# Reordering of the per-batch attention pipeline on the Pool, Activation and Tensor engines

A Trainium2 kernel in raw Bass, reviewed for correctness before it was run.

## The reference

~~~python
import numpy as np
import jax
import jax.numpy as jnp
def _softmax(x, axis=-1):
    return jax.nn.softmax(x, axis=axis)
def _gelu(x):
    return jax.nn.gelu(x, approximate=True)
def _silu(x):
    return jax.nn.silu(x)
def _sigmoid(x):
    return jax.nn.sigmoid(x)
def _layernorm(x, axis=-1, eps=1e-05):
    m = jnp.mean(x, axis=axis, keepdims=True)
    v = jnp.var(x, axis=axis, keepdims=True)
    return (x - m) / jnp.sqrt(v + eps)
def _scatter_add(tgt, idx, src, axis=0):
    return tgt.at[idx].add(src)
def _segment_sum(src, seg, n):
    return jax.ops.segment_sum(src, seg, n)
kernel_name = 'mk_adaln_d1_jaxref_r8_c929d4'
def setup_inputs(seed: int=0):
    np.random.seed(seed)
    _w = jnp.asarray
    def _L0_attn_setup():
        import jax, jax.numpy as jnp
        import numpy as np
        import math
        EMBED = 128
        HEADS = 16
        HEAD_DIM = EMBED // HEADS
        HIDDEN = 512
        NUM_BUCKETS = 32
        MAX_DISTANCE = 128
        LN_EPS = 1e-06
        KQ_EPS = 1e-06
        def _rms_norm(xs, weight):
            xf = xs.astype(jnp.float32)
            var = jnp.mean(jnp.square(xf), axis=-1, keepdims=True)
            ys = xs * jax.lax.rsqrt(var + LN_EPS) * weight
            return ys.astype(xs.dtype)
        def _normalize_kq(kq):
            ss = jnp.sum(jnp.square(kq), axis=-1, keepdims=True)
            return kq * jax.lax.rsqrt(ss + KQ_EPS)
        def _rel_position_bucket(rp):
            rp = -jnp.minimum(rp, 0)
            max_exact = NUM_BUCKETS // 2
            is_small = rp < max_exact
            safe = jnp.maximum(rp, 1).astype(jnp.float32)
            large = max_exact + (jnp.log(safe / max_exact) / math.log(MAX_DISTANCE / max_exact) * (NUM_BUCKETS - max_exact)).astype(jnp.int32)
            large = jnp.minimum(large, NUM_BUCKETS - 1)
            return jnp.where(is_small, rp, large)
        key = jax.random.key(seed)
        ks = jax.random.split(key, 8)
        B, S = (2, 256)
        w = 0.02
        return {'x': jax.random.normal(ks[0], (B, S, EMBED), dtype=jnp.float32), 'ln1_w': jnp.ones((EMBED,), jnp.float32), 'Wq': jax.random.normal(ks[1], (EMBED, EMBED), jnp.float32) * w, 'Wk': jax.random.normal(ks[2], (EMBED, EMBED), jnp.float32) * w, 'Wv': jax.random.normal(ks[3], (EMBED, EMBED), jnp.float32) * w, 'rel_bias': jax.random.normal(ks[4], (NUM_BUCKETS, HEADS), jnp.float32) * w, 'scale': jnp.ones((HEADS,), jnp.float32), 'Wo': jax.random.normal(ks[5], (EMBED, EMBED), jnp.float32) * w, 'ln2_w': jnp.ones((EMBED,), jnp.float32), 'W1': jax.random.normal(ks[6], (EMBED, HIDDEN), jnp.float32) * w, 'W2': jax.random.normal(ks[7], (HIDDEN, EMBED), jnp.float32) * w}
    _L0_attn_in = _L0_attn_setup()
    def _L0_ffn_setup():
        import jax, jax.numpy as jnp
        import numpy as np
        E = 32
        K = 4
        H = 128
        I = 96
        ROUTED_SCALING_FACTOR = 1.0
        key = jax.random.key(seed)
        k0, k1, k2, k3, k4, k5 = jax.random.split(key, 6)
        return {'hidden_states': jax.random.normal(k0, (1, 256, H), jnp.float32), 'gate_w': jax.random.normal(k1, (E, H), jnp.float32) * 0.02, 'w1': jax.random.normal(k2, (E, H, I), jnp.float32) * 0.02, 'w3': jax.random.normal(k3, (E, H, I), jnp.float32) * 0.02, 'w2': jax.random.normal(k4, (E, I, H), jnp.float32) * 0.02, 'e_bias': jax.random.normal(k5, (E,), jnp.float32) * 0.02}
    _L0_ffn_in = _L0_ffn_setup()
    _L0_c = _w((lambda *s: np.random.randn(*s).astype(np.float32) * 0.05)(16, 128))
    _L0_wmod = _w((lambda *s: np.random.randn(*s).astype(np.float32) * 0.05)(128, 6 * 128) * 128 ** (-0.5))
    _d = {'L0_attn_x': _L0_attn_in['x'], 'L0_attn_ln1_w': _L0_attn_in['ln1_w'], 'L0_attn_Wq': _L0_attn_in['Wq'], 'L0_attn_Wk': _L0_attn_in['Wk'], 'L0_attn_Wv': _L0_attn_in['Wv'], 'L0_attn_rel_bias': _L0_attn_in['rel_bias'], 'L0_attn_scale': _L0_attn_in['scale'], 'L0_attn_Wo': _L0_attn_in['Wo'], 'L0_attn_ln2_w': _L0_attn_in['ln2_w'], 'L0_attn_W1': _L0_attn_in['W1'], 'L0_attn_W2': _L0_attn_in['W2'], 'L0_ffn_gate_w': _L0_ffn_in['gate_w'], 'L0_ffn_w1': _L0_ffn_in['w1'], 'L0_ffn_w3': _L0_ffn_in['w3'], 'L0_ffn_w2': _L0_ffn_in['w2'], 'L0_ffn_e_bias': _L0_ffn_in['e_bias'], 'L0_c': _L0_c, 'L0_wmod': _L0_wmod}
    _x0 = _d['L0_attn_x']
    _d['L0_attn_x'] = jax.random.normal(jax.random.fold_in(jax.random.key(seed), 1), (16, 256, 128), dtype=_x0.dtype)
    del _x0
    return _d
def reference(L0_attn_x, L0_attn_ln1_w, L0_attn_Wq, L0_attn_Wk, L0_attn_Wv, L0_attn_rel_bias, L0_attn_scale, L0_attn_Wo, L0_attn_ln2_w, L0_attn_W1, L0_attn_W2, L0_ffn_gate_w, L0_ffn_w1, L0_ffn_w3, L0_ffn_w2, L0_ffn_e_bias, L0_c, L0_wmod):
    def _L0_attn_ref(x, ln1_w, Wq, Wk, Wv, rel_bias, scale, Wo, ln2_w, W1, W2):
        import jax, jax.numpy as jnp
        import numpy as np
        import math
        EMBED = 128
        HEADS = 16
        HEAD_DIM = EMBED // HEADS
        HIDDEN = 512
        NUM_BUCKETS = 32
        MAX_DISTANCE = 128
        LN_EPS = 1e-06
        KQ_EPS = 1e-06
        def _rms_norm(xs, weight):
            xf = xs.astype(jnp.float32)
            var = jnp.mean(jnp.square(xf), axis=-1, keepdims=True)
            ys = xs * jax.lax.rsqrt(var + LN_EPS) * weight
            return ys.astype(xs.dtype)
        def _normalize_kq(kq):
            ss = jnp.sum(jnp.square(kq), axis=-1, keepdims=True)
            return kq * jax.lax.rsqrt(ss + KQ_EPS)
        def _rel_position_bucket(rp):
            rp = -jnp.minimum(rp, 0)
            max_exact = NUM_BUCKETS // 2
            is_small = rp < max_exact
            safe = jnp.maximum(rp, 1).astype(jnp.float32)
            large = max_exact + (jnp.log(safe / max_exact) / math.log(MAX_DISTANCE / max_exact) * (NUM_BUCKETS - max_exact)).astype(jnp.int32)
            large = jnp.minimum(large, NUM_BUCKETS - 1)
            return jnp.where(is_small, rp, large)
        B, S, E = x.shape
        xn = _rms_norm(x, ln1_w)
        q = (xn @ Wq).reshape(B, S, HEADS, HEAD_DIM)
        k = (xn @ Wk).reshape(B, S, HEADS, HEAD_DIM)
        v = (xn @ Wv).reshape(B, S, HEADS, HEAD_DIM)
        q = _normalize_kq(q)
        k = _normalize_kq(k)
        pos = jnp.arange(S, dtype=jnp.int32)
        bucket = _rel_position_bucket(pos[None, :] - pos[:, None])
        bias = rel_bias[bucket]
        bias = jnp.transpose(bias, (2, 0, 1))[None]
        attn = jnp.einsum('bqhd,bkhd->bhqk', q, k) + bias
        attn = attn * scale[None, :, None, None]
        causal = pos[None, :] - pos[:, None] < 0
        attn = jnp.where(causal[None, None], attn, -1000000.0)
        attn = jax.nn.softmax(attn, axis=-1)
        y = jnp.einsum('bhqk,bkhd->bqhd', attn, v).reshape(B, S, E)
        y = y @ Wo + x
        z = _rms_norm(y, ln2_w)
        z = jax.nn.relu(z @ W1) @ W2
        return z + y
    def _L0_ffn_ref(hidden_states, gate_w, w1, w3, w2, e_bias):
        import jax, jax.numpy as jnp
        import numpy as np
        E = 32
        K = 4
        H = 128
        I = 96
        ROUTED_SCALING_FACTOR = 1.0
        orig_shape = hidden_states.shape
        x = hidden_states.reshape(-1, orig_shape[-1])
        T = x.shape[0]
        router_logits = x @ gate_w.T
        scores = jax.nn.sigmoid(router_logits.astype(jnp.float32))
        _, topk_ids = jax.lax.top_k(scores + e_bias[None, :], K)
        topk_w = jnp.take_along_axis(scores, topk_ids, axis=1)
        topk_w = topk_w / jnp.sum(topk_w, axis=1, keepdims=True)
        combine = jnp.zeros((T, E), jnp.float32).at[jnp.arange(T)[:, None], topk_ids].add(topk_w)
        g = jnp.einsum('th,ehi->tei', x, w1)
        u = jnp.einsum('th,ehi->tei', x, w3)
        a = jax.nn.silu(g) * u * combine[:, :, None].astype(x.dtype)
        out = jnp.einsum('tei,eih->th', a, w2)
        out = out * ROUTED_SCALING_FACTOR
        return out.reshape(orig_shape)
    x = L0_attn_x
    mod = (_silu(L0_c) @ L0_wmod).reshape(L0_c.shape[0], 6, 1, -1)
    sa, ca, ga, sb, cb, gb = (mod[:, 0], mod[:, 1], mod[:, 2], mod[:, 3], mod[:, 4], mod[:, 5])
    ga = (2 * (ga >= 0) - 1) * jnp.maximum(jnp.abs(ga), 0.25)
    gb = (2 * (gb >= 0) - 1) * jnp.maximum(jnp.abs(gb), 0.25)
    h = _layernorm(x, axis=-1) * (1 + ca) + sa
    x = x + ga * _L0_attn_ref(h, L0_attn_ln1_w, L0_attn_Wq, L0_attn_Wk, L0_attn_Wv, L0_attn_rel_bias, L0_attn_scale, L0_attn_Wo, L0_attn_ln2_w, L0_attn_W1, L0_attn_W2)
    h = _layernorm(x, axis=-1) * (1 + cb) + sb
    x = x + gb * _L0_ffn_ref(h, L0_ffn_gate_w, L0_ffn_w1, L0_ffn_w3, L0_ffn_w2, L0_ffn_e_bias)
    return x
_drawn_inputs = setup_inputs
def setup_inputs(seed=0):
    import zlib
    import numpy as np
    out = dict(_drawn_inputs(seed))
    spreads = {'L0_attn_ln1_w': (1.0, 0.6), 'L0_attn_scale': (1.0, 0.6), 'L0_attn_ln2_w': (1.0, 0.6)}
    factors = {'L0_attn_Wq': 8.0,
     'L0_attn_Wk': 8.0,
     'L0_attn_Wv': 8.0,
     'L0_attn_rel_bias': 8.0,
     'L0_attn_Wo': 8.0,
     'L0_attn_W1': 3.719,
     'L0_attn_W2': 3.129,
     'L0_ffn_gate_w': 8.0,
     'L0_ffn_w1': 8.0,
     'L0_ffn_w3': 8.0,
     'L0_ffn_w2': 8.0,
     'L0_ffn_e_bias': 8.0}
    for name, (base, spread) in spreads.items():
        noise = np.random.default_rng([zlib.crc32(name.encode()), seed]).standard_normal(out[name].shape)
        drawn = base * np.exp(spread * noise) if base else spread * noise
        out[name] = jnp.asarray(drawn.astype(out[name].dtype))
    for name, factor in factors.items():
        out[name] = (out[name] * factor).astype(out[name].dtype)
    return out
~~~

## The kernel before

This version passed the check below.

Parts that the change does not touch are left out, as marked.

~~~python
from contextlib import ExitStack
import numpy as np
import concourse.bass as bass
from concourse import mybir
ALU = mybir.AluOpType
ACT = mybir.ActivationFunctionType
F32 = mybir.dt.float32
BF16 = mybir.dt.bfloat16
I32 = mybir.dt.int32
U32 = mybir.dt.uint32
AX_X = mybir.AxisListType.X
RMAX = bass.bass_isa.ReduceOp.max
P = 128
NB, SEQ, D = 16, 256, 128
TPB = SEQ // P
NT = NB * TPB
H, HD = 16, 8
HID = 512
NBUCKET, MAXDIST = 32, 128
NE, TOPK, INNER = 32, 4, 96
LN_EPS, RMS_EPS, KQ_EPS = 1e-5, 1e-6, 1e-6
MASKED = -1e30
SAFE = 80.0
RL = 3 * P
UNITS = H // 2
HW = SEQ + P
UW = 2 * HW
QH = 4
DW = 144
YROWS = NT * P * TOPK
REGION = NB * SEQ + P
DUMMY = NE * REGION
XTILES = NT * TOPK + NE
XG = 4
SLOTS = 64
LIVES = YROWS // (SLOTS * P)
YGROUP = 4
XSTEPS = XTILES // XG
GROUP = 4
NPAIR = NB // 2
S_A, S_B = 0, 2
PRE, CTX = 4, 6
# ... lines 43 to 53 left out
def build(nc, x, ln1_w, Wq, Wk, Wv, rel_bias, scale, Wo, ln2_w, W1, W2, gate_w, w1, w3, w2, e_bias, c, wmod,
          onehot, out):
    ctx = ExitStack()
    with ctx:
        def sb(name, shape, dt=F32):
            return ctx.enter_context(nc.sbuf_tensor(name, shape, dt))
        def sem(name):
            return ctx.enter_context(nc.semaphore(name))
        def dram(name, shape):
            return nc.dram_tensor(name, shape, F32, kind="Internal").ap()
# ... lines 64 to 97 left out
        X = sb("X", [P, NT, D])
        YQ = sb("YQ", [P, NT * D + GROUP * TPB * TOPK * DW])
        Y = YQ[:, 0:NT * D].rearrange("p (n d) -> p n d", d=D)
        BIAS = sb("BIAS", [P, UNITS, UW])
# ... lines 102 to 110 left out
        XH = sb("XH", [P, TPB, D])
        hT = [sb(f"hT{i}", [P, SEQ]) for i in range(2)]
        HB = [sb(f"HB{i}", [P, TPB, D]) for i in range(2)]
        ssq = [sb(f"ssq{i}", [P, TPB]) for i in range(2)]
        hsq = sb("hsq", [P, TPB, D])
        QKN = sb("QKN", [P, 2 * TPB * P])
        QKR = sb("QKR", [P, 2 * TPB * P])
        sq = QKR
        RAW = [sb(f"RAW{i}", [P, TPB, 3 * D]) for i in range(2)]
        head_of = sb("head_of", [P, H])
        hmask = sb("hmask", [P, QH])
        QKT = YQ[:, NT * D:]
        QM = [QKT[:, i * (QH + 1) * SEQ:i * (QH + 1) * SEQ + QH * SEQ].rearrange("p (j t) -> p j t", j=QH)
              for i in range(2)]
        KT = [QKT[:, i * (QH + 1) * SEQ + QH * SEQ:(i + 1) * (QH + 1) * SEQ] for i in range(2)]
        V = [sb(f"V{i}", [P, TPB, H, 32]) for i in range(2)]
        NARG = 2 * TPB * H + TPB
# ... lines 128 to 132 left out
        L = [sb(f"L{i}", [P, UW]) for i in range(2)]
        LM = sb("LM", [P, UW])
        PR = [sb(f"PR{i}", [P, UW]) for i in range(4)]
        YT = sb("YT", [P, H // 4, SEQ])
        rden = sb("rden", [P, TPB, H])
        YN = sb("YN", [P, TPB, D])
        YNT = sb("YNT", [P, SEQ])
        raw_flat = [RAW[i][:, :, :].rearrange("p t d -> p (t d)") for i in range(2)]
        mT = [raw_flat[i][:, 0:SEQ] for i in range(2)]
        YS = [raw_flat[i][:, SEQ:SEQ + TPB * D].rearrange("p (t d) -> p t d", t=TPB) for i in range(2)]
# ... lines 143 to 150 left out
        ROWS = [f.rearrange("p (t k w) -> p t k w", t=TPB, k=TOPK) for f in h2_flat]
# ... lines 152 to 158 left out
        OH = [sb(f"OH{i}", [P, TPB, TOPK, NE], BF16) for i in range(2)]
        OHT = sb("OHT", [P, TPB, TOPK, NE])
# ... lines 161 to 198 left out
        G = [f[:, i * TPB * TOPK * D:(i + 1) * TPB * TOPK * D].rearrange("p (t k d) -> p t k d", t=TPB, k=TOPK)
# ... lines 200 to 204 left out
        PS = ctx.enter_context(nc.psum_tensor("PS", [P, 8, 512], F32))
# ... lines 206 to 381 left out
        def _(pool):
# ... lines 383 to 399 left out
            pool.iota(iota_e[:, :], [[1, NE]], base=0, channel_multiplier=0, allow_small_or_imprecise_dtypes=True)
            pool.iota(tile_no[:, :], [[P, 2]], base=0, channel_multiplier=1, allow_small_or_imprecise_dtypes=True)
            pool.iota(place_no[:, :], [[P * TPB * TOPK, NB], [1, TPB * TOPK]], base=0, channel_multiplier=TPB * TOPK,
                      allow_small_or_imprecise_dtypes=True)
            for j, first in enumerate((YGROUP - 1, YGROUP + 2 * XG)):
                pool.iota(group_no[:, j:j + 1], [[0, 1]], base=first, channel_multiplier=YGROUP,
                          allow_small_or_imprecise_dtypes=True)
            pool.memset(zero[:, :], 0.0)
            pool.memset(yidx[:, :].bitcast(F32), 0.0)
            pool.wait_ge(s["sc_dve"], 2)
            pool.memset(QKT, 0.0)
            pool.memset(V[0][:, :, :, :], 0.0)
            pool.wait_ge(s["md_dve"], 1)
            pool.memset(pad_row[:, :], 0.0).then_inc(s["zero_ready"], 1)
            st(pool.memset(V[1][:, :, :, :], 0.0))
            st.wait()
            for v in V:
                last = pool.memset(v[:, :, :, HD:HD + 1], 1.0)
            last.then_inc(s["pool_c"], 1)
            nqk = 2 * TPB * H
            STEPS_N = 15
            def scale_h(b, par):
                pool.wait_ge(s["xh_ready"], b + 1)
                settle(pool)
                pool.tensor_tensor(HB[par][:, :, :], XH[:, :, :], moda[:, bass.ds(b, 1), 1, :].to_broadcast([P, TPB, D]),
                                   ALU.mult).then_inc(s["h_scaled"], 1)
            def shift_h(b, par):
                pool.wait_ge(s["h_scaled"], b + 1)
                settle(pool)
                pool.tensor_tensor(HB[par][:, :, :], HB[par][:, :, :],
                                   moda[:, bass.ds(b, 1), 0, :].to_broadcast([P, TPB, D]), ALU.add).then_inc(s["h_ready"], 1)
            def keep_h(b, par):
                pool.wait_ge(s["h_ready"], b + 1)
                settle(pool)
                pool.tensor_copy(tok(Y, b, 0, TPB), HB[par][:, :, :]).then_inc(s["h_kept"], 1)
            def h_rows(b, par):
                if b >= 2:
                    pool.wait_ge(s["hT_ready"], b - 1)
                    settle(pool)
                scale_h(b, par)
                shift_h(b, par)
                keep_h(b, par)
            def squares(b, par):
                pool.wait_ge(s["raw_done"], b + 1)
                settle(pool)
                qk = RAW[par][:, :, 0:2 * D].rearrange("p t (q d) -> p t q d", q=2)
                pool.tensor_tensor(sq[:, :].rearrange("p (q t d) -> p t q d", q=2, t=TPB), qk, qk,
                                   ALU.mult).then_inc(s["sq_done"], 1)
            def norms(b, hb=None, par=None):
                step = Steps(pool, "pool_n", alone=True)
                step.at = (b - 1) * STEPS_N
                pool.wait_ge(s["ss_ready"], b + 1)
                settle(pool)
                step(pool.tensor_scalar(em[:, :], arg[:, nqk:], KQ_EPS, None, ALU.mult))
                step.wait()
                step(pool.tensor_tensor(arg[:, 0:nqk].rearrange("p (q t h) -> p q t h", q=2, t=TPB),
                                        nt1[:, 0:nqk].rearrange("p (q t h) -> p q t h", q=2, t=TPB),
                                        em[:, :].unsqueeze(1).unsqueeze(3).to_broadcast([P, 2, TPB, H]), ALU.add))
                step.wait()
                step(pool.tensor_scalar(rs[:, :].bitcast(I32), arg[:, :].bitcast(I32), -0.5, float(0x5f3759df),
                                        ALU.mult, ALU.add))
                for i in range(3):
                    step.wait()
                    step(pool.tensor_tensor(nt1[:, :], rs[:, :], rs[:, :], ALU.mult))
                    if hb is not None and i == 0:
                        scale_h(hb, par)
                    step.wait()
                    step(pool.tensor_tensor(nt2[:, :], nt1[:, :], arg[:, :], ALU.mult))
                    if hb is not None and i == 1:
                        shift_h(hb, par)
                    step.wait()
                    step(pool.tensor_scalar(nt1[:, :], nt2[:, :], -0.5, 1.5, ALU.mult, ALU.add))
                    if hb is not None and i == 2:
                        keep_h(hb, par)
                    step.wait()
                    last = step(pool.tensor_tensor(rs[:, :], rs[:, :], nt1[:, :], ALU.mult))
                step.wait()
                pool.sem_inc(s["rs_done"], 1)
                assert step.n == STEPS_N, step.n
            def values(b, par):
                pool.wait_ge(s["rs_done"], b + 1)
                if not at(b, 0):
                    pool.wait_ge(s["pv_done"], (b - 1) * 4 + 2)
                settle(pool)
                for t in range(TPB):
                    last = pool.tensor_scalar(V[par][:, t, :, 0:HD].rearrange("p (g c) d -> p c g d", c=QH),
                                              RAW[par][:, t, 2 * D:3 * D].rearrange("p (c g d) -> p c g d", c=QH, g=QH),
                                              rs[:, nqk + t:nqk + t + 1], None, ALU.mult)
                last.then_inc(s["v_ready"], 1)
            def row_max(b, units):
                with pool.If(big == 1):
                    for u in units:
                        pool.wait_ge(s["g_in"], b * UNITS + u + 1)
                        settle(pool)
                        pool.partition_all_reduce(LM[:, :], L[u % 2][:, :], P, RMAX).then_inc(s["g_max"], 1)
            def sequence(b, par, left=NB):
                row_max(b, range(0, 2))
                if left >= 1:
                    values(b + 1, 1 - par)
                row_max(b, range(2, 4))
                if left >= 2:
                    squares(b + 2, par)
                    if left >= 4:
                        pool.wait_ge(s["hT_ready"], b + 3)
                        settle(pool)
                        norms(b + 2, b + 4, par)
                    else:
                        norms(b + 2)
                row_max(b, range(4, UNITS))
            pool.wait_ge(s["ld_moda0"], 16)
            settle(pool)
            h_rows(0, 0)
            h_rows(1, 1)
            squares(0, 0)
            h_rows(2, 0)
            values(0, 0)
            squares(1, 1)
            pool.wait_ge(s["hT_ready"], 2)
            settle(pool)
            norms(1, 3, 1)
            pool.wait_ge(s["flag_ready"], 1)
            big = pool.value_load(flagi[0:1, 0:1], min_val=0, max_val=1)
            pool.wait_ge(s["ld_moda"], 16)
            settle(pool)
            sequence(0, 0)
            with pool.Fori(0, 5) as two:
                b = two * 2 + 1
                sequence(b, 1)
                sequence(b + 1, 0)
            for left in range(4, -1, -1):
                sequence(NB - 1 - left, left % 2 ^ 1, left)
            def scatter(g):
                for j in range(GROUP):
                    b = g * GROUP + j
                    pool.wait_ge(s["pos_ready"], b + 1)
                    pool.wait_ge(s["h2_copies"], b + 1)
                    settle(pool)
                    for t in range(TPB):
                        for k in range(TOPK):
                            pool.indirect_dma_start(
                                out=xs, out_offset=bass.IndirectOffsetOnAxis(
                                    ap=posi[j][:, t * TOPK + k:t * TOPK + k + 1], axis=0),
                                in_=ROWS[j][:, t, k, :], in_offset=None).then_inc(s[f"scat{j}"], 16)
            with pool.Fori(0, NB // GROUP) as g:
                scatter(g)
            def y_rows(life):
                for half in range(2):
                    groups = SLOTS // YGROUP // 2
                    for q in range(groups):
                        m = life * (2 * groups) + half * groups + q
                        ends_at = pool.value_load(passes_of[:, bass.ds(m, 1)], min_val=1, max_val=XG * (XSTEPS + 2))
                        pool.wait_ge(s["y_ev"], ends_at)
                        settle(pool)
                        for j in range(YGROUP):
                            n = (half * groups + q) * YGROUP + j
                            pool.indirect_dma_start(
                                out=ys, out_offset=bass.IndirectOffsetOnAxis(ap=yidx[:, n:n + 1], axis=0),
                                in_=YQ[:, n * D:(n + 1) * D], in_offset=None).then_inc(s[f"yst{n // 16}"], 16)
            pool.wait_ge(s["tw_ready"], 1)
            passes_of = treg[0:1, 6, :]
            with pool.Fori(0, LIVES) as life:
                y_rows(life)
        @block.scalar
        def _(act):
            xv = x.rearrange("b (t p) d -> p (b t) d", p=P)
            act.dma_start(X[:, 0:8, :], xv[:, 0:8, :]).then_inc(s["ld_x0"], 16)
            act.sem_inc(s["exp_done"], 2)
            act.wait_ge(s["ld_c"], 16)
            act.activation(cth[:, :], csb[:, :], ACT.Tanh, scale=0.5).then_inc(s["sc_act"], 1)
            for i in range(1, 4):
                act.dma_start(X[:, i * 8:(i + 1) * 8, :], xv[:, i * 8:(i + 1) * 8, :]).then_inc(s["ld_x"], 16)
            def make_hT(b, par):
                act.wait_ge(s["xt_done"], b + 1)
                if not at(b, 0, 1):
                    act.wait_ge(s["qkv_done"], b - 1)
                act.activation(hT[par][:, :], bank(CTX, SEQ), ACT.Copy)
                for t in range(TPB):
                    last = act.activation(hsq[:, t, :], HB[par][:, t, :], ACT.Square, accum_out=ssq[par][:, t:t + 1])
                last.then_inc(s["hT_ready"], 1)
            def raw(b, par):
                act.wait_ge(s["qkv_done"], b + 1)
                act.activation(RAW[par][:, :, :], PS[:, PRE:PRE + TPB, 0:3 * D], ACT.Copy).then_inc(s["raw_done"], 1)
            def qk_heads(b, par):
                act.wait_ge(s["qkt_done"], 2 * b + 1)
                act.activation(KT[par], bank(PRE, SEQ, SEQ), ACT.Copy)
                for j in range(2):
                    last = act.activation(QM[par][:, j, 0:SEQ - 1], bank(PRE, SEQ - 1, 1), ACT.Identity,
                                          scale=hmask[:, j:j + 1])
                last.then_inc(s["qkt_act"], 1)
            def x_hat(b):
                act.wait_ge(s["h_scaled"], b)
                for t in range(TPB):
                    last = act.activation(XH[:, t, :], tok1(X, b, t), ACT.Identity,
                                          bias=nmr[:, bass.ds(b * TPB + t, 1)], scale=rstd[:, bass.ds(b * TPB + t, 1)])
                last.then_inc(s["xh_ready"], 1)
            def exp(b, u):
                act.wait_ge(s["l_ready"], b * UNITS + u + 1 + 2)
                if u % 2 == 0:
                    act.wait_ge(s["pv_done"], b * 4 + u // 2 + 1)
                act.activation(PR[u % 4][:, :], L[u % 2][:, :], ACT.Exp).then_inc(s["exp_done"], 1)
            def context(b, half):
                act.wait_ge(s["pv_done"], b * 4 + 2 * half + 2 + 2)
                if half == 0 and not at(b, 0):
                    act.wait_ge(s["o2_done"], b)
                v = bank(CTX + half).rearrange("p (g t) -> p g t", t=SEQ)
                act.activation(YT[:, 2 * half:2 * half + 2, 1:SEQ], v[:, :, 0:SEQ - 1], ACT.Copy)
                act.activation(YT[:, 2 * half:2 * half + 2, 0:1], v[:, :, SEQ - 1:SEQ], ACT.Copy
                               ).then_inc(s["yt_ready"], 1)
            def yn_T(b):
                act.wait_ge(s["o4_done"], b + 1)
                act.activation(YNT[:, :], bank(CTX + 1, SEQ), ACT.Copy).then_inc(s["ynt_ready"], 1)
            def stage(b, n):
                act.wait_ge(s["y_ready"], b + 1)
                if not at(b, 0, 1):
                    act.wait_ge(s["m_t"], b - 1)
                act.activation(YS[n % 2], tok(Y, b, 0, TPB), ACT.Copy).then_inc(s["ys_staged"], 1)
            def sequence(b, par, first=False, left=NB):
                exp(b, 0)
                exp(b, 1)
                if not first:
                    context(b - 1, 1)
                if left == 0:
                    act.wait_ge(s["v_ready"], NB)
                    act.wait_ge(s["qn_done"], NB)
                    stage(0, 0)
                    stage(1, 1)
                if left >= 2:
                    raw(b + 2, par)
                exp(b, 2)
                exp(b, 3)
                if left >= 1:
                    qk_heads(b + 1, 1 - par)
                exp(b, 4)
                exp(b, 5)
                context(b, 0)
                if not first:
                    yn_T(b - 1)
                exp(b, 6)
                if left >= 3:
                    make_hT(b + 3, 1 - par)
                exp(b, 7)
                if left >= 5:
                    x_hat(b + 5)
            make_hT(0, 0)
            raw(0, 0)
            make_hT(1, 1)
            raw(1, 1)
            act.wait_ge(s["ss_ready"], 1)
            make_hT(2, 0)
            act.wait_ge(s["hm_ready"], 1)
            act.wait_ge(s["pool_c"], 1)
            qk_heads(0, 0)
            sequence(0, 0, first=True)
            with act.Fori(0, 5) as two:
                b = two * 2 + 1
                sequence(b, 1)
                sequence(b + 1, 0)
            for left in range(4, -1, -1):
                sequence(NB - 1 - left, left % 2 ^ 1, left=left)
            def m_evac(b, n):
                act.wait_ge(s["m_t"], b + 1)
                act.activation(mT[n % 2], bank(0, SEQ), ACT.Copy).then_inc(s["m_tev"], 1)
            def relu(b, n):
                act.wait_ge(s["m_hid"], b + 1)
                act.activation(hid[n % 2][:, :, :].rearrange("p (a c) t -> p a (c t)", a=2), PS[:, 1:3, :],
                               ACT.Relu).then_inc(s["relu_act"], 1)
            def normal(b, n, k, used):
                act.wait_ge(s["ln_ready"], k + 1)
                if not at(b, 0, 1, 2, 3):
                    act.wait_ge(s[f"scat{n}"], used * (16 * TPB * TOPK))
                for t in range(TPB):
                    c_ = (n % 2) * TPB + t
                    last = act.activation(H2[n][:, t, :], tok1(X, b, t), ACT.Identity, bias=nmr_g[:, c_:c_ + 1],
                                          scale=rstd_g[:, c_:c_ + 1])
                last.then_inc(s["xn_ready"], 1)
            def routed(b, n):
                act.wait_ge(s["r_t"], b + 1)
                act.activation(H2T[n % 2], bank(4, SEQ), ACT.Copy).then_inc(s["r_tev"], 1)
                act.wait_ge(s["r_lg"], b + 1)
                act.activation(th[n % 2][:, :, :].rearrange("p t e -> p (t e)"), bank(5, TPB * NE),
                               ACT.Tanh, scale=0.5).then_inc(s["r_th"], 1)
            def copies(b, n):
                act.activation(ROWS[n][:, :, 1:TOPK, 0:D], H2[n].unsqueeze(2).to_broadcast([P, TPB, TOPK - 1, D]),
                               ACT.Copy)
                act.activation(ROWS[n][:, :, :, D + 1], place_no[:, bass.ds(b * TPB * TOPK, TPB * TOPK)]
                               .rearrange("p (t k) -> p t k", t=TPB), ACT.Copy).then_inc(s["h2_copies"], 1)
            def turn(products, rows, places, nxt, k, used):
                for i, batch in enumerate(products):
                    m_evac(*batch)
                    if i > 0 and not places:
                        for row in rows:
                            normal(*row, k, used)
                    relu(*batch)
                if places or not products:
                    for batch in rows:
                        normal(*batch, k, used)
                for batch in nxt:
                    stage(*batch)
                for batch in rows:
                    routed(*batch)
                for batch in rows:
                    copies(*batch)
            m_evac(0, 0)
            context(NB - 1, 1)
            relu(0, 0)
            yn_T(NB - 1)
            stage(2, 2)
            m_evac(1, 1)
            stage(3, 3)
            normal(0, 0, 0, 0)
            relu(1, 1)
            routed(0, 0)
            copies(0, 0)
            m_evac(2, 2)
            relu(2, 2)
            m_evac(3, 3)
            normal(1, 1, 1, 0)
            routed(1, 1)
            relu(3, 3)
            copies(1, 1)
            stage(4, 0)
            stage(5, 1)
            all_turns(act, turn)
            def silu(i, par):
                act.wait_ge(s["gu_pe"], i + 1)
                act.wait_ge(s["a_dve"], i + 1)
                act.activation(sg[par].rearrange("p (a b i) -> p a b i", a=2, b=2),
# ... lines 727 to 772 left out
        def _(pe):
# ... lines 774 to 776 left out
            pe.transpose(bank(0, NB), cth[:, :], ident[0:NB, 0:NB]).then_inc(s["sc_pe"], 1)
            pe.wait_ge(s["sc_dve"], 2)
            pe.wait_ge(s["ld_wm"], 16)
            pe.matmul(PS[0:NB, 2, :], scT[:, :], wm[:, 0:4 * D], start=True, stop=True)
            pe.matmul(PS[0:NB, 1, 0:2 * D], scT[:, :], wm[:, 4 * D:6 * D], start=True, stop=True).then_inc(s["md_pe"], 1)
            pe.wait_ge(s["ld_b"], 64)
            pe.matmul(PS[0:H, 3, 0:RL], relb[:, :], oneh[:, :], start=True, stop=True).then_inc(s["dr_pe"], 1)
            pe.wait_ge(s["ld_w"], 16 * 5)
            pe.transpose(bank(4, NE), gate[:, :], ident[0:NE, 0:NE]).then_inc(s["gt_pe"], 1)
            pe.wait_ge(s["gt_dve"], 1)
            def h_T(b, par):
                pe.wait_ge(s["h_ready"], b + 1)
                if not at(b, 0):
                    pe.wait_ge(s["hT_ready"], b)
                if not at(b, 0, 1, 2):
                    pe.wait_ge(s["yt_ready"], 2 * (b - 3) + 1)
                for t in range(TPB):
                    last = pe.transpose(bank(CTX, P, t * P), HB[par][:, t, :], ident[:, :])
                last.then_inc(s["xt_done"], 1)
            def qkv(b, par):
                pe.wait_ge(s["hT_ready"], b + 1)
                if at(b, 1):
                    pe.wait_ge(s["raw_done"], 1)
                elif not at(b, 0):
                    pe.wait_ge(s["qkt_act"], b - 1)
                    pe.wait_ge(s["qkt_dve"], b - 1)
                for t in range(TPB):
                    last = pe.matmul(bank(PRE + t, 3 * D), hT[par][:, t * P:(t + 1) * P], wqkv[:, :], start=True, stop=True)
                last.then_inc(s["qkv_done"], 1)
            def qk_T(b, raws):
                pe.wait_ge(s["qn_done"], b + 1)
                pe.wait_ge(s["raw_done"], raws)
                for qk in range(2):
                    for t in range(TPB):
                        last = pe.transpose(bank(PRE, P, qk * SEQ + t * P), QKN[:, (qk * TPB + t) * P:(qk * TPB + t + 1) * P],
                                            ident[:, :])
                last.then_inc(s["qkt_done"], 1)
                for t in range(TPB):
                    last = pe.transpose(bank(PRE + 1, P, t * P), QKN[:, t * P:(t + 1) * P], ident[:, :])
                last.then_inc(s["qkt_done"], 1)
            def pair(b, par, j):
                if j == 0:
                    pe.wait_ge(s["qkt_act"], b + 1)
                if j == 2:
                    pe.wait_ge(s["qkt_dve"], b + 1)
                pe.wait_ge(s["l_ready"], b * UNITS + 2 * j + 2)
                for quad in range(QH):
                    r = slice(quad * QH * HD, (quad + 1) * QH * HD)
                    pe.matmul(bank(S_A + quad, SEQ), KT[par][r, 0:P], QM[par][r, j, :], start=True, stop=True)
                for quad in range(QH):
                    r = slice(quad * QH * HD, (quad + 1) * QH * HD)
                    last = pe.matmul(bank(S_A + quad, P, SEQ), KT[par][r, P:SEQ], QM[par][r, j, P:SEQ],
                                     start=True, stop=True)
                    if quad == 1:
                        last.then_inc(s["qk_done"], 1)
                last.then_inc(s["qk_done"], 1)
            def products(b, par, g, h_done=None):
                pe.wait_ge(s["exp_done"], b * UNITS + 2 * g + 2 + 2)
                if g == 0:
                    pe.wait_ge(s["v_ready"], b + 1)
                    pe.wait_ge(s["hT_ready"], h_done)
                    if not at(b, 0):
                        pe.wait_ge(s["yt_ready"], 2 * b - 1)
                if g == 2 and not at(b, 0):
                    pe.wait_ge(s["y_ready"], b)
                dst = bank(CTX + g // 2, SEQ, (g % 2) * SEQ)
                for j in range(4):
                    h, pr = 4 * g + j, PR[(2 * g + j // 2) % 4]
                    o = dst[32 * j:32 * j + 32, :]
                    pe.matmul(o, V[par][:, 0, h, :], pr[:, (j % 2) * HW:(j % 2) * HW + SEQ],
                              start=True, stop=False, skip_group_check=True)
                for j in range(4):
                    h, pr = 4 * g + j, PR[(2 * g + j // 2) % 4]
                    o = dst[32 * j:32 * j + 32, :]
                    last = pe.matmul(o[:, P:SEQ], V[par][:, 1, h, :], pr[:, (j % 2) * HW + SEQ:(j % 2 + 1) * HW],
                                     start=False, stop=True, skip_group_check=True)
                last.then_inc(s["pv_done"], 1)
            def ctx_T(b, heads=None):
                pe.wait_ge(s["yt_ready"], 2 * b + 2)
                if heads is not None:
                    pe.wait_ge(s["qkt_act"], heads)
                    pe.wait_ge(s["qkt_dve"], heads)
                for t in range(TPB):
                    for g in range(H // 4):
                        last = pe.transpose(bank(PRE + t, P, g * P), YT[:, g, t * P:(t + 1) * P], ident[:, :])
                last.then_inc(s["o2_done"], 1)
            def yn_T(b):
                pe.wait_ge(s["o3_done"], b + 1)
                for t in range(TPB):
                    last = pe.transpose(bank(CTX + 1, P, t * P), YN[:, t, :], ident[:, :])
                last.then_inc(s["o4_done"], 1)
            def y_out(b):
                pe.wait_ge(s["ynt_ready"], b + 1)
                for t in range(TPB):
                    last = pe.matmul(bank(CTX + 1, P, SEQ + t * P), YNT[:, t * P:(t + 1) * P], wo[:, :], start=True, stop=True)
                last.then_inc(s["o5_done"], 1)
            def sequence(b, par, first=False, left=NB):
                if not first:
                    products(b - 1, 1 - par, 3)
                if left >= 2:
                    qkv(b + 2, par)
                pair(b, par, 1)
                products(b, par, 0, b + 3 if left >= 2 else NB)
                if left >= 1:
                    qk_T(b + 1, b + 3 if left >= 2 else NB)
                pair(b, par, 2)
                products(b, par, 1)
                if not first:
                    ctx_T(b - 1, b + 2 if left >= 1 else NB)
                pair(b, par, 3)
                if not first:
                    yn_T(b - 1)
                if left >= 3:
                    h_T(b + 3, 1 - par)
                if not first:
                    y_out(b - 1)
                if left >= 1:
                    pair(b + 1, 1 - par, 0)
                products(b, par, 2)
            h_T(0, 0)
            qkv(0, 0)
            h_T(1, 1)
            qkv(1, 1)
            h_T(2, 0)
            qk_T(0, 2)
            pair(0, 0, 0)
            sequence(0, 0, first=True)
            pe.wait_ge(s["ld_v"], 16 * 9)
            with pe.Fori(0, 5) as two:
                b = two * 2 + 1
                sequence(b, 1)
                sequence(b + 1, 0)
            for left in range(4, -1, -1):
                sequence(NB - 1 - left, left % 2 ^ 1, left=left)
            def m_transposes(b, n):
                pe.wait_ge(s["ys_staged"], b + 1)
                for t in range(TPB):
                    last = pe.transpose(bank(0, P, t * P), YS[n % 2][:, t, :], ident[:, :])
                last.then_inc(s["m_t"], 1)
            def hidden(b, n):
                pe.wait_ge(s["m_tev"], b + 1)
                for ch in range(HID // P):
                    last = pe.matmul(bank(1 + ch // 2, SEQ, (ch % 2) * SEQ), w1s[:, ch * P:(ch + 1) * P],
                                     mT[n % 2], start=True, stop=True)
                last.then_inc(s["m_hid"], 1)
            def mlp_out(b, n):
                pe.wait_ge(s["relu_act"], b + 1)
                if at(b, 1):
                    pe.wait_ge(s["y_ready"], NB)
                elif not at(b, 0):
                    pe.wait_ge(s["z_done"], b)
                for t in range(TPB):
                    for ch in range(HID // P):
                        last = pe.matmul(bank(3 + 4 * (n % 2), P, t * P), hid[n % 2][:, ch, t * P:(t + 1) * P], w2s[:, ch, :],
                                         start=(ch == 0), stop=(ch == HID // P - 1))
                last.then_inc(s["m_z"], 1)
            def logits(b, n):
                pe.wait_ge(s["h2_ready"], b + 1)
                for t in range(TPB):
                    last = pe.transpose(bank(4, P, t * P), H2[n][:, t, :], ident[:, :])
                last.then_inc(s["r_t"], 1)
                pe.wait_ge(s["r_tev"], b + 1)
                for t in range(TPB):
                    last = pe.matmul(bank(5, NE, t * NE), H2T[n % 2][:, t * P:(t + 1) * P], gateT[:, :],
                                     start=True, stop=True)
                last.then_inc(s["r_lg"], 1)
            def count(at, left, right, start=False):
                for k in range(TOPK):
                    last = pe.matmul(bank(6, NE, at * NE), left[:, :], right[:, k, :], start=start and k == 0, stop=True,
                                     skip_group_check=True)
                return last
            def all_before(n):
                count(0, rest, OH[n % 2][:, 0, :, :])
                return count(0, onesb, OH[n % 2][:, 1, :, :])
            def ranks(b, n):
                pe.wait_ge(s["r_mask"], b + 1)
                if not at(b, 0):
                    all_before(n + 1)
                    count(1, rest, OH[(n + 1) % 2][:, 1, :, :])
                count(0, tri, OH[n % 2][:, 0, :, :], start=at(b, 0))
                count(1, onesb, OH[n % 2][:, 0, :, :])
                count(1, tri, OH[n % 2][:, 1, :, :]).then_inc(s["r_rank"], 1)
            def turn(products, rows, places, nxt, k, used):
                for i in range(2):
                    if products:
                        m_transposes(*products[i])
                    if places and i == 0:
                        ranks(*places[0])
                    if products:
                        hidden(*products[i])
                        mlp_out(*products[i])
                if places:
                    ranks(*places[1])
                for batch in rows:
                    logits(*batch)
            pe.wait_ge(s["l_ready"], NB * UNITS + 1)
            m_transposes(0, 0)
            products(NB - 1, 1, 3)
            pe.wait_ge(s["l_ready"], NB * UNITS + 2)
            pe.wait_ge(s["w1_scaled"], 1)
# ... lines 977 to 1087 left out
        def _(dve):
# ... lines 1089 to 1314 left out
            STEPS_M, STEPS_R, STEPS_G = 4, 11, 17
# ... lines 1316 to 1392 left out
            def place(b, j):
# ... lines 1394 to 1404 left out
                assert step.n == STEPS_R, step.n
            def turn(products, rows, places, nxt, k, used):
                for i in range(2):
                    if places and i == 0:
# ... lines 1409 to 1562 left out
NAMES = ["x", "ln1_w", "Wq", "Wk", "Wv", "rel_bias", "scale", "Wo", "ln2_w", "W1", "W2", "gate_w", "w1", "w3", "w2",
         "e_bias", "c", "wmod"]
def kernel(L0_attn_x, L0_attn_ln1_w, L0_attn_Wq, L0_attn_Wk, L0_attn_Wv, L0_attn_rel_bias, L0_attn_scale,
# ... lines 1566 to 1574 left out
    for name, value in zip(NAMES + ["onehot"], values):
        a = np.ascontiguousarray(value)
        arrays[f"in_{name}"] = a
        args.append(nc.dram_tensor(f"in_{name}", a.shape, mybir.dt.from_np(a.dtype), kind="ExternalInput").ap())
    out = nc.dram_tensor("out", (NB, SEQ, D), F32, kind="ExternalOutput").ap()
# ... lines 1580 to 1583 left out
~~~

## The change

The change retimes one step of the software-pipelined attention loop. The Tensor engine issues the QKV projection of batch b+2 and the second logit pair before the last value product of the previous batch, so logits reach the softmax sooner. The Activation engine correspondingly evacuates that product's context half after `exp(b, 2)`, and Pool squares the new Q/K rows before it scales the values, which wait for the delayed product. No arithmetic, buffer or semaphore count changes.

~~~diff
--- before.py
+++ after.py
@@ -493,13 +493,14 @@
                         settle(pool)
                         pool.partition_all_reduce(LM[:, :], L[u % 2][:, :], P, RMAX).then_inc(s["g_max"], 1)
             def sequence(b, par, left=NB):
                 row_max(b, range(0, 2))
+                if left >= 2:
+                    squares(b + 2, par)
                 if left >= 1:
                     values(b + 1, 1 - par)
                 row_max(b, range(2, 4))
                 if left >= 2:
-                    squares(b + 2, par)
                     if left >= 4:
                         pool.wait_ge(s["hT_ready"], b + 3)
                         settle(pool)
                         norms(b + 2, b + 4, par)
@@ -615,18 +616,18 @@
                 act.activation(YS[n % 2], tok(Y, b, 0, TPB), ACT.Copy).then_inc(s["ys_staged"], 1)
             def sequence(b, par, first=False, left=NB):
                 exp(b, 0)
                 exp(b, 1)
-                if not first:
-                    context(b - 1, 1)
                 if left == 0:
                     act.wait_ge(s["v_ready"], NB)
                     act.wait_ge(s["qn_done"], NB)
                     stage(0, 0)
                     stage(1, 1)
                 if left >= 2:
                     raw(b + 2, par)
                 exp(b, 2)
+                if not first:
+                    context(b - 1, 1)
                 exp(b, 3)
                 if left >= 1:
                     qk_heads(b + 1, 1 - par)
                 exp(b, 4)
@@ -870,13 +871,13 @@
                 for t in range(TPB):
                     last = pe.matmul(bank(CTX + 1, P, SEQ + t * P), YNT[:, t * P:(t + 1) * P], wo[:, :], start=True, stop=True)
                 last.then_inc(s["o5_done"], 1)
             def sequence(b, par, first=False, left=NB):
-                if not first:
-                    products(b - 1, 1 - par, 3)
                 if left >= 2:
                     qkv(b + 2, par)
                 pair(b, par, 1)
+                if not first:
+                    products(b - 1, 1 - par, 3)
                 products(b, par, 0, b + 3 if left >= 2 else NB)
                 if left >= 1:
                     qk_T(b + 1, b + 3 if left >= 2 else NB)
                 pair(b, par, 2)
~~~

## The check

The check is the build for the chip, then a run in the instruction-level simulator with its race detector on. The run must end, and the outputs must be finite and agree with the reference within bounds. The ways it can end:

A. it passes
B. a data race: two accesses to the same memory (SBUF, PSUM or DRAM) that nothing orders, a PSUM bank conflict among them
C. a semaphore race: a wait that different increments can meet, or an increment or clear that is not ordered with a wait and can change what the wait sees
D. deadlock or hang: instructions wait on each other for ever, whether the build finds the cycle, the simulator stops, or the run times out
E. NaN or inf turns up in an output or on the way
F. wrong values: finite, but they differ from the reference by more than the check allows
G. a read of memory that was never written or still holds another tile's data, or an access out of bounds
H. the build refuses the kernel: no space, an operand or instruction that the hardware rules do not allow, or a check of the builder such as low-precision accumulation
I. the chip stops the program with an error

## The review, before the run

**Counts after the move.**
- `exp_done`, `l_ready` and evidently `pv_done` carry an offset of 2.
- `products(b-1,3)` brings `pv_done` to 4b+2. `exp(b,2)`, `context(b-1,1)` and `values(b+1)` each wait for exactly 4b+2.
- `exp(b,0)` needs only 4b+1, which is `products(b-1,2)` from the previous sequence. PR[0..1] and PR[2..3] stay protected, and each V half is still guarded.

**Deadlock.**
- `pair(b,1)` waits for `l_ready` 8b+4, which is unit 1 of batch b. That unit needs `pair(b,0)` and `exp(b-1,7)`, both independent of `products(b-1,3)`.
- `raw(b+2)` needs `qkv(b+2)`, now first on PE. `squares(b+2)` needs only that raw.
- `values(b+1)` then waits for a product that PE issues after `pair(b,1)`. No cycle was found.
- At `left == 0` the stage waits (`v_ready` 16, `qn_done` 16) are met by sequence 14.

**PSUM.**
- Bank 7 goes from `products(b-1,2)` and `(b-1,3)` to `context(b-1,1)`, then `ctx_T` (`yt_ready` 2b), then `yn_T` through `o3_done`. That order holds.
- Bank 6 is still guarded by `yt_ready` 2b-1 and `hT_ready`.
- PRE is safe because `qk_T` waits for `raw_done` b+3.
- Accumulation groups still start and stop within one `products` call.

**YT.** `context(b-1,0)` waited for `o2_done`, and `ctx_T(b-1)` waits for both halves. Safe.

**QKR (`sq`).** `norms(b+1)` waited for `ss_ready` b+2 before `squares(b+2)` overwrites it. `raw_done` also implies vector work up to logit unit (b,1), at least what the old `values` wait implied. Safe as far as visible.

**RAW: the least trusted place.** `values(b+1, 1 - par)` reads `RAW[1-par][..., 2*D:3*D]`. One sequence later `raw(b+3)` overwrites that buffer. `raw` waits only for `qkv_done`, and `qkv` waits for `hT_ready`, `qkt_act` and `qkt_dve`. None of these names `v_ready`.

Before the change, Pool ran `values(b+1)` and then `squares(b+2)`. Its `sq_done` therefore also covered the value read, and the vector engine's sum of squares carried that order through `l_ready` and `exp(b+1,1)` to `raw(b+3)`. Now `sq_done` fires before `values(b+1)`, so this path is lost.

For b ≤ 10 another path remains. `x_hat(b+5)` waits for `h_scaled` b+5, raised inside `norms(b+2, b+4)` after `values(b+1)`, and it precedes `raw(b+3)` on Activation.

The tail drops it, since `if left >= 5: x_hat(b + 5)` is false from b = 11:
- `values(12)` in Pool sequence 11 against `raw(14)` in Activation sequence 12, both on RAW[0].
- `values(13)` in Pool sequence 12 against `raw(15)` in Activation sequence 13, both on RAW[1].

For the first pair, `make_hT(14)` depends on `h_ready` 15 from Pool sequence 10, before `values(12)`. `qkt_act` 13 leads back to `rs_done` 13, also sequence 10. `products(12,0)` does wait for `v_ready` 13, but PE issues it after `qkv(14)`, so it does not hold `raw(14)`.

`row_max` would give an order only when `big == 1`. Normalised Q/K and small biases should keep the logits far below 80.

The remaining possible path is `rs_done` 14, through the vector engine's Q/K normalisation of batch 13. It helps only if that step precedes logit unit (12,1). The vector code is not shown. `qk_T(b+1)` comes after `pair(b,1)` and `products(b,0)` on PE, which suggests normalisation is placed after unit (b,1), in the gap before the next logits. Then nothing orders the two accesses. In simulated time they lie far apart, so values would stay right, but an ordering-based detector would report them. The explicit `act.wait_ge(s["v_ready"], NB)` before `stage` covers only the later reuse.

**Other.** Shapes, dtypes, initialisation and numerics are unchanged.

Chances: A 37%, B 53%, C 2%, D 4%, E 1%, F 1%, G 1%, H 0.5%, I 0.5%.

Forecast: B.

## The result

The version failed with a data race.

~~~text
RaceCondition: Single-core race (core 0)
WRITE(RAW0) without proper synchronization with prior op READ(RAW0) which is Pool instruction #316, but this WRITE is only synchronized with Pool instructions through #315.
Prior Instruction I-1280 :  PL TensorScalarPtr out=[dt.float32@V0_set:[[1024, 128], [32, 4], [128, 4], [1, 8]]] in=[dt.float32@RAW0_set+256:[[768, 128], [1, 128]], dt.float32@rs_set+64:[[66, 128], [1, 1]]] op0=AluOpType.mult reverse0=False op1=AluOpType.bypass reverse1=False apply_transpose=False is_tensor_scalar_addr=False is_scalar_tensor_tensor=False is_tensor_tensor_scan=False negate_second_output=False 
Current Instruction I-2578 : ACT Activation wait:S[qkv_done]>=15 out=[dt.float32@RAW0_set:[[768, 128], [1, 768]]] in=[dt.float32@PS_set+2048:[[4096, 128], [512, 2], [1, 384]], 0, 1, 0] func=ActivationFunctionType.Copy  update:S[raw_done]++1
~~~

## The repair

A later version passed the same check. Against the failing version:

~~~diff
--- before.py
+++ after.py
@@ -573,18 +573,20 @@
                 act.wait_ge(s["xt_done"], b + 1)
                 if not at(b, 0, 1):
                     act.wait_ge(s["qkv_done"], b - 1)
                 act.activation(hT[par][:, :], bank(CTX, SEQ), ACT.Copy)
                 for t in range(TPB):
                     last = act.activation(hsq[:, t, :], HB[par][:, t, :], ACT.Square, accum_out=ssq[par][:, t:t + 1])
                 last.then_inc(s["hT_ready"], 1)
             def raw(b, par):
                 act.wait_ge(s["qkv_done"], b + 1)
+                if not at(b, 0, 1):
+                    act.wait_ge(s["v_ready"], b - 1)
                 act.activation(RAW[par][:, :, :], PS[:, PRE:PRE + TPB, 0:3 * D], ACT.Copy).then_inc(s["raw_done"], 1)
             def qk_heads(b, par):
                 act.wait_ge(s["qkt_done"], 2 * b + 1)
                 act.activation(KT[par], bank(PRE, SEQ, SEQ), ACT.Copy)
                 for j in range(2):
                     last = act.activation(QM[par][:, j, 0:SEQ - 1], bank(PRE, SEQ - 1, 1), ACT.Identity,
                                           scale=hmask[:, j:j + 1])
                 last.then_inc(s["qkt_act"], 1)
             def x_hat(b):
~~~

## Why

**The fault.** Pool's `values(b + 1, 1 - par)` reads the last third of `RAW[par]`, through `RAW[par][:, t, 2 * D:3 * D]`. Activation's `raw` later overwrites the whole buffer with `act.activation(RAW[par][:, :, :], ...)`. In the failing version `raw` waits only for `act.wait_ge(s["qkv_done"], b + 1)`. Nothing in it names the value read, although `values` raises `v_ready` when it ends.

**Reading the message.** The write waits for `qkv_done` >= 15, so b + 1 = 15 and it is `raw(14)`, issued as `raw(b + 2, par)` in Activation sequence 12 into `RAW0`. The read writes V0 and takes RAW0 from column 256 = 2*D. Its scalar is rs column 64, which is `nqk + t` with nqk = 2*2*16 = 64 and t = 0. It is therefore the first of the two instructions in an even batch's `values`.

That batch is 12, from Pool sequence 11:
- Batches up to 10 are excluded. `x_hat(15)` in Activation sequence 10 waits for `h_scaled` 15, which Pool raises in sequence 10, after `values(10)` in sequence 9.
- `values(14)` follows `raw(14)` by way of `raw_done` and `rs_done`.

**How the order was lost.** Before the change, Pool sequence 11 ran `values(12)` and then `squares(13)`. Waiting for `sq_done` 14 therefore also covered the value read. The change put `squares(b + 2, par)` first, so `sq_done` now fires before the value read. Apart from `settle`, the other unconditional Pool signals after `values(12)` in sequence 11 are its own `v_ready` 13 and those inside `norms(13, 15, par)`. `row_max` raises no signal unless `big == 1`.

The message says the write is synchronised through Pool #315 and the read is #316. This fits a synchronised prefix that ends at `squares(13)`, although the numbering of waits and `settle` is not shown.

In sequences 0 to 10, `x_hat(b + 5)` waits for `h_scaled` b+5. Pool raises it in `norms(b + 2, b + 4, par)`, after `values(b + 1)`, and that covers `raw(b + 3)`. From b = 11 the guard `if left >= 5:` removes the cover. `values(13)` against `raw(15)` looks exposed in the same way, but the run reported only one pair.

**The other two hunks.** The Activation and Tensor moves did not carry this order. `context(11, 1)` waits for products that use V of batch 11. `products(12, 0)`, which does wait for `v_ready` 13, came after `qkv(14)` on PE both before and after the change. Restoring only the Pool order should also remove this race (not run).

**The repair.** The lines `if not at(b, 0, 1):` and `act.wait_ge(s["v_ready"], b - 1)` remove the fault. `raw(14)` now waits for `v_ready` 13, which is reached when `values(0)` to `values(12)` have finished; `raw(15)` waits for 14. Batches 0 and 1 are first fills and need no wait.

This is a real dependency on the read that the tool reported, so it cures the fault and does not merely silence the check. It adds no cycle: `values(12)` needs `pv_done` 46, which `products(10, 3)` supplies in PE sequence 11. The repaired version passed. The repair touches nothing else and keeps all three reorderings.

**Not settled.** The vector engine's use of `sq_done`, and its path on to `l_ready` or elsewhere, lies in lines left out. That `sq_done` was the old carrier follows by elimination and from the #315/#316 boundary. The run also does not show whether any value would have been wrong.

## On a chip

The hazard exists on a chip too: the Trainium skill's "Trainium Architecture — The Big Picture" says the engines synchronise only through semaphores and that unsynchronised access to the same memory is a real hazard. If Pool fell behind, `raw(14)` could overwrite the value columns before `values(12)` read them, giving wrong attention values for batch 12. By the code, Pool's waits for `values(12)` are met in sequence 11 and the write comes in sequence 12, so it would have to lag far; no chip run is shown.

## The review in hindsight

The review was right, and named the pair that the tool reported: "`values(12)` in Pool sequence 11 against `raw(14)` in Activation sequence 12, both on RAW[0]".

The deciding step was to ask what the old instruction order on Pool had been ordering for free: "Its `sq_done` therefore also covered the value read". It then looked for a replacement path and found `x_hat(b+5)` with `h_scaled`. It followed that path into the unrolled tail, where `if left >= 5:` drops it. Checking only the ten sequences in the loop (five trips of two) would have missed the pair.

The remaining doubt, whether `rs_done` 14 reached the write through vector code that is left out, was stated as such, and the tool's report agrees with the reading taken from PE order.

## What to carry to other kernels

When two instructions swap places on one engine, list what the later one's semaphore used to cover: its waiters may have relied on it for the earlier one as well. For each buffer reused on alternate trips, look for a wait in the writer that names each reader, and where one is missing, trace the indirect path with numbers. Repeat that trace in the unrolled prologue and tail, because a guard such as `if left >= 5:` can remove the only remaining link.
